# A change to a kernel

A Trainium2 kernel in raw Bass. Each change is traced through the code before it is run; then its result is given, and at the end why.

## The inputs

The reference program's inputs, by name, type and shape:

~~~text
x: float32 [512, 768]
src: int32 [8704]
dst: int32 [8704]
edge_type_3: int32 [8704]
edge_type_4: int32 [8704]
L0_gnn_W1: float32 [768, 6144]
L0_gnn_a_src1: float32 [8, 768]
L0_gnn_a_dst1: float32 [8, 768]
L0_gnn_b1: float32 [6144]
L0_gnn_W2: float32 [6144, 768]
L0_gnn_a_src2: float32 [1, 768]
L0_gnn_a_dst2: float32 [1, 768]
L0_gnn_b2: float32 [768]
L1_gnn_W1: float32 [3, 768, 768]
L1_gnn_q1: float32 [768, 4]
L1_gnn_k1: float32 [768, 4]
L1_gnn_b1: float32 [768]
L1_gnn_W2: float32 [3, 768, 768]
L1_gnn_q2: float32 [768, 1]
L1_gnn_k2: float32 [768, 1]
L1_gnn_b2: float32 [768]
L2_gnn_W1: float32 [4, 768, 768]
L2_gnn_root1: float32 [768, 768]
L2_gnn_b1: float32 [768]
L2_gnn_W2: float32 [4, 768, 768]
L2_gnn_root2: float32 [768, 768]
L2_gnn_b2: float32 [768]
L2_gnn_W3: float32 [4, 768, 768]
L2_gnn_root3: float32 [768, 768]
L2_gnn_b3: float32 [768]
L3_gnn_W1: float32 [768, 768]
L3_gnn_b1: float32 [768]
L3_gnn_W2: float32 [768, 768]
L3_gnn_b2: float32 [768]
~~~

## The kernel

This version passes the check below. Parts that the changes do not touch are left out, as marked.

~~~python
from contextlib import ExitStack
import concourse.bass as bass
import numpy as np
from concourse import mybir
F32 = mybir.dt.float32
F32R = mybir.dt.float32r
BF16 = mybir.dt.bfloat16
F16 = mybir.dt.float16
I16 = mybir.dt.int16
I32 = mybir.dt.int32
ALU = mybir.AluOpType
ACT = mybir.ActivationFunctionType
P = 128
N = 512
D = 768
E = 8704
NB = N // P
KB = D // P
HW = D // 2
HEADS0 = 8
HEADS1 = 4
REL3 = 3
REL4 = 4
CH = E // P
# ... lines 25 to 36 left out
def count_edges(nc, edges, counts, masks, flag):
    with ExitStack() as ctx:
        def sb(name, shape, dt):
            return ctx.enter_context(nc.sbuf_tensor(name, shape, dt))
        def sem(name):
            return ctx.enter_context(nc.semaphore(name))
# ... lines 43 to 45 left out
        first = sb("first", [P, CH], F32)
# ... lines 47 to 52 left out
        whole = sb("whole", [P, 2, NB, N], F32)
        sum_a = sb("sum_a", [P, 2, NB, N], F32)
        sum_b = sb("sum_b", [P, 2, NB, N], F32)
        total = sb("total", [P, NB, N], F32)
# ... lines 57 to 64 left out
        mask = src_hot[:, 4 * NB:8 * NB]
        ps = ctx.enter_context(nc.psum_tensor("count_ps", [P, 2, NB, N], F32))
# ... lines 67 to 78 left out
        scaled = sem("scaled")
# ... lines 80 to 90 left out
        turned = sem("turned")
# ... lines 92 to 159 left out
            def copy(dst, src, bias=0.0, scale=1.0):
                return nc.scalar.activation(dst, src, ACT.Copy, bias=bias, scale=scale)
# ... lines 162 to 273 left out
        def _(pe):
# ... lines 275 to 291 left out
            for t in range(4):
                for m in range(NB):
# ... lines 294 to 300 left out
                    for s in range(NB):
                        mm = nc.tensor.transpose(turned_tile(t, m)[:, s * P:(s + 1) * P],
                                                 has_edge[:, NB * t + s, m * P:(m + 1) * P], ident_b[:])
                    mm.then_inc(turned, 1)
            pe.wait_ge(most_ready, 1)
            pe.wait_ge(mask_dve, 1)
            nc.tensor.transpose(ps[0:1, 1, 0, 0:P], most[:], ident_f[:]).then_inc(turned, 1)
# ... lines 308 to 314 stand in the diff
def tile_at(h, s):
    return W_AT + 12 * h + s + 2 * max(h - 1, 0) + (2 if h and s > 5 else 0)
def result_at(h, c):
    return (tile_at(h + 1, 5) if h + 1 < HEADS1 else tile_at(h, 11)) + 1 + c
def relational_items():
    items = []
    for h in range(HEADS1):
        for s in range(REL3 * NB):
            items.append((h, s, None))
            if h and s == 5:
                items += [(h - 1, None, 0), (h - 1, None, 1)]
    return items + [(HEADS1 - 1, None, 0), (HEADS1 - 1, None, 1)]
def graph_layers(nc, x, weights, attn0, attn1, attn2, bias_cols, bias_rows, counts, masks, flag, kept, out):
    PASSES = 2 * WEIGHT_BLOCKS
    with ExitStack() as ctx:
        def sb(name, shape, dt):
            return ctx.enter_context(nc.sbuf_tensor(name, shape, dt))
        def sem(name):
            return ctx.enter_context(nc.semaphore(name))
        cols_x = sb("cols_x", [P, 2, KB, N], F32R)
        wide = [sb(f"wide{i}", [P, 2, KB * N], F32R) for i in range(3)]
        prob = sb("prob", [P, 2, NB, N], F32R)
        w_pair = sb("w_pair", [P, 2, 2, KB, HW], F32R)
        w_raw = sb("w_raw", [P, 3, 2, HW], F32)
        acc = sb("acc", [P, NB, D], F32)
        multi = sb("multi", [P, NB * D], F32)
        mask = sb("edge_mask", [P, NB, N], BF16)
        xt = sb("xt", [P, 2, N], F32)
        yt = sb("yt", [P, 2, N], F32)
        hv = sb("hv", [P, 2, HW], F32)
        v_bc = sb("v_bc", [P, N], F32)
        r_den = sb("r_den", [P, N], F32)
        q_rows = sb("q_rows", [4, N], F32R)
        ident = sb("ident", [P, P], F32)
        ones = sb("ones", [P, P], F32R)
        pick = sb("pick", [4, 2, P], F32R)
        b_cols = sb("b_cols", [P, HEADS0 * KB + KB], F32)
# ... lines 352 to 358 stand in the diff
        mx1 = sb("mx1", [P, REL3, HEADS1, NB], F32)
        uv = sb("uv", [P, 2, NB], F32)
        uv1 = sb("uv1", [P, 2, REL3, HEADS1, NB], F32)
        uvc = sb("uvc", [P, REL3, HEADS1, NB, 4], F32)
# ... lines 363 to 368 left out
        rows = [wide[i][:].rearrange("p a (m f) -> p a m f", m=NB) for i in range(3)]
        cols_y = [wide[i][:].rearrange("p a (k n) -> p a k n", k=KB) for i in (2, 1)]
        prob_sets = [prob, cols_x]
        count16 = [multi[:, 1024 * r:1024 * (r + 1)].bitcast(I16).rearrange("p (m n) -> p m n", m=NB) for r in range(3)]
        vec = multi[:, 1024:1024 + 2 * D].rearrange("p (a f) -> p a f", a=2)
        vec4 = multi[:].rearrange("p (a f) -> p a f", a=NB)
        resid = multi[:].rearrange("p (m f) -> p m f", m=NB)
        scale_bc = multi[:, 1024:].rearrange("p (r n) -> p r n", r=REL4)
        y_tiles = [yt[:, 0], yt[:, 1], multi[:, 2560:2560 + N]]
# ... lines 378 to 383 stand in the diff
        yt_row = yt[:].rearrange("p a n -> p (a n)")[:, 0:D]
        b_row = yt[:].rearrange("p a n -> p (a n)")[:, 0:D]
        xt_row = xt[:].rearrange("p a n -> p (a n)")[:, 0:D]
        ps = ctx.enter_context(nc.psum_tensor("ps", [P, 8, N], F32))
        raw_in = [sem(f"raw_in{p}") for p in range(3)]
        consts = sem("consts")
        w_high = sem("w_high")
        w_low = sem("w_low")
        prod_done = sem("prod_done")
        tile_copied = sem("tile_copied")
        rows_ready = sem("rows_ready")
# ... lines 395 to 398 left out
        misc_done = sem("misc_done")
        kc_ready = sem("kc_ready")
        uv_ready = sem("uv_ready")
        q_ready = sem("q_ready")
        vb_ready = sem("vb_ready")
        rd_done = sem("rd_done")
        max_done = sem("max_done")
# ... lines 406 to 409 left out
        x_pre = sem("x_pre")
        x_exp = sem("x_exp")
# ... lines 412 to 417 stand in the diff
        turn_done = sem("turn_done")
        turn_hi = sem("turn_hi")
# ... lines 420 to 431 left out
        vec_in = sem("vec_in")
# ... lines 433 to 437 left out
        kept_out = sem("kept_out")
        block = ctx.enter_context(nc.Block())
        @block.sync
        def _(sp):
            for p in range(3):
                sp.dma_start(w_raw[:, p], weights[0, p]).then_inc(raw_in[p], 16)
            with sp.Fori(1, PASSES) as j:
                for p in range(3):
                    sp.wait_ge(w_low, j * 3 + (p - 2))
                    sp.dma_start(w_raw[:, p], weights[bass.ds(j, 1), p]).then_inc(raw_in[p], 16)
        @block.gpsimd
        def _(pool):
            nc.gpsimd.memset(ident[:], 0.0).then_inc(consts, 1)
            nc.gpsimd.memset(ones_f, 1.0).then_inc(consts, 1)
# ... lines 452 to 464 stand in the diff
                pe.wait_ge(free, value)
                for k in range(KB):
                    if m == 0 and k % 2 == 0:
                        pe.wait_ge(w_low, j * 3 + (k // 2 + 1))
                    for a, b in ((0, 0), (0, 1), (1, 0)):
                        mm = nc.tensor.matmul(ps[:, m, 0:HW], left[:, a, k, m * P:(m + 1) * P], w_pair[:, slot_of[0], b, k, :],
                                              start=(k == 0 and a + b == 0), stop=(k == KB - 1 and a == 1))
                mm.then_inc(prod_done, 1)
            slot_of = [0]
            def turn_small(table, width):
# ... lines 475 to 482 stand in the diff
            def turn(count):
                for f in range(KB):
                    if f >= 2:
                        pe.wait_ge(turn_lo, count + f - 1)
                    for m in range(NB):
                        mm = nc.tensor.transpose(ps[:, 4 + f % 2, m * P:(m + 1) * P], acc[:, m, f * P:(f + 1) * P], ident[:])
                    mm.then_inc(turn_done, 1)
# ... lines 490 to 494 left out
            def head(h, parity, j_rows, j_out, with_next, with_last):
                if with_next:
                    for u in range(8):
# ... lines 498 to 503 left out
                        else:
                            product(j_rows + 1, m, cols_x, tile_copied, h * 8 + (8 + m + 1))
                        if u == 0:
# ... lines 507 to 536 stand in the diff
                    for a in range(2):
                        mm = nc.tensor.matmul(ps[:, 6, :], ones[:], prob[:, a, s, :], start=(s + a == 0), stop=(s + a == NB))
                mm.then_inc(misc_done, 1)
                pe.wait_ge(rows_ready, h * 8 + 8)
                for f in range(KB):
                    if with_last or f >= 2:
                        pe.wait_ge(agg_read, h * 6 + (f - 1))
                    for s in range(NB):
                        for a, b in ((0, 0), (0, 1), (1, 0)):
# ... lines 546 to 552 stand in the diff
                    slot_of[0] = n
                    if n == 0 and before is tile_copied:
# ... lines 555 to 560 stand in the diff
                if u < 4:
                    product(0, u % 4, cols_x, turn_lo, KB)
# ... lines 563 to 567 left out
                    h = i * 2 + (1 + odd)
                    head(h, 1 - odd, h * 4, h * 4 + 2, True, True)
# ... lines 570 to 576 stand in the diff
            turn_small(uvc[:, 0, 0], 4)
            pe.wait_ge(q_ready, 18)
            spread_uv()
            def row_sums(source, weights_of, first_sem, first_value, units):
# ... lines 581 to 586 left out
                for u in range(8):
# ... lines 588 to 597 left out
                    mm.then_inc(row_done, 1)
            pe.wait_ge(x_lo, 84)
            pe.wait_ge(rows_split, NB)
            row_sums(rows[0], prob, acc_added, 69, 0)
            pe.wait_ge(acc_ready, 1)
            turn(KB)
# ... lines 604 to 610 stand in the diff
            pe.wait_ge(turn_lo, 2 * KB)
            for r in range(REL3):
                for u in range(8):
                    n, m = u // 4, u % 4
                    slot_of[0] = n
                    if r == 0 and n == 0:
                        product(32, m, cols_x, row_read, 4 + m + 1)
                    else:
# ... lines 619 to 627 stand in the diff
            for g in range(2):
                if g:
                    pe.wait_ge(vb_ready, 9 + g)
                turn_uv(g)
# ... lines 632 to 638 stand in the diff
                if r == 0 and h >= 2:
                    pe.wait_ge(agg_read, 48 + 2 * (h - 1))
                    pe.wait_ge(rd_done, 8 + h - 1)
# ... lines 642 to 672 left out
            pe.wait_ge(uv_ready, 11)
            for r in range(REL3):
                if r:
                    pe.wait_ge(vb_ready, 21 + r)
                turn_small(uvc[:, r, 0], 4)
# ... lines 678 to 684 stand in the diff
            row_sums(rows[1], prob_sets[1], row_read, 13, 16)
            pe.wait_ge(x_lo, 152)
# ... lines 687 to 759 left out
        def _(act):
            def copy(dst, src):
                return nc.scalar.activation(dst, src, ACT.Copy)
            def split_high(j, slot, wait=True):
                for p in range(3):
                    act.wait_ge(raw_in[p], j * 16 + 16)
# ... lines 766 to 776 stand in the diff
            def copy_v(count):
                act.wait_ge(misc_done, count)
                copy(v_bc[:], ps[:, 6, :]).then_inc(vb_ready, 1)
            def copy_uv(count, target):
                act.wait_ge(misc_done, count)
                copy(target[0], ps[:, 7, :])
                copy(target[1], ps[:, 6, :]).then_inc(vb_ready, 1)
# ... lines 784 to 786 left out
            def elu_exponential(w, slot, y, bias, part=slice(0, P)):
                act.wait_ge(x_pre, w + 1)
                nc.scalar.activation(xt[part, slot], xt[part, slot], ACT.Exp)
                nc.scalar.activation(y[part], y[part], ACT.Identity, bias=bias).then_inc(x_exp, 1)
            def high(w, y, dst, part=slice(0, P)):
                act.wait_ge(x_mid, w + 1)
                copy(dst, y[part]).then_inc(x_hi, 1)
# ... lines 794 to 800 left out
            act.dma_start(vec, attn0[0:1].partition_broadcast(P)).then_inc(vec_in, 16)
            act.dma_start(count16[0], counts[TOTAL]).then_inc(cnt_in, 16)
            act.dma_start(mask[:], masks[0]).then_inc(mask_in, 16)
# ... lines 804 to 806 left out
            def head(h, parity, j_rows, j_out, with_next, with_last):
# ... lines 808 to 820 stand in the diff
                    act.dma_start(vec, attn0[bass.ds(h + 2, 1)].partition_broadcast(P)).then_inc(vec_in, 16)
                else:
                    copy_rows(h * 5 + 1, 2)
# ... lines 824 to 834 left out
                for f in range(KB + 1):
                    if f < KB:
                        elu_exponential(h * 10 + (4 + f), f % 2, y_tiles[f % 3], b_cols[:, bass.ds(h * KB + f, 1)])
# ... lines 838 to 844 stand in the diff
            act.wait_ge(rows_ready, 8)
            act.dma_start(vec, attn0[1:2].partition_broadcast(P)).then_inc(vec_in, 16)
# ... lines 847 to 865 left out
            def keep(layer):
                act.wait_ge(acc_ready, layer + 1)
                act.dma_start(kept, acc[:]).then_inc(kept_out, 16)
            act.wait_ge(x_lo, 84)
# ... lines 870 to 885 stand in the diff
                        copy_rows(45 + 8 * (r - 1) + u + 1, 2)
                if r:
                    act.wait_ge(max_done, 9 + 4 * r)
                    act.dma_start(mask[:], masks[1 + r]).then_inc(mask_in, 16)
# ... lines 890 to 897 stand in the diff
            def exp_item(i):
                if i < len(items):
                    h, s, c = items[i]
                    if c is None:
# ... lines 902 to 908 stand in the diff
                    if c is None:
# ... lines 910 to 916 stand in the diff
                        elif g < REL3 * HEADS1 and s % 4 == 1:
# ... lines 918 to 924 stand in the diff
                    stage(i)
            act.dma_start(acc[:, 0:2], attn2.partition_broadcast(P)).then_inc(vec_in, 16)
            act.dma_start(mask[:], masks[1]).then_inc(mask_in, 16)
# ... lines 928 to 934 stand in the diff
                        copy_rows(93 + 2 * r - 1, 2)
                    if r and u == 7:
                        act.wait_ge(max_done, 21 + r)
                        act.dma_start(mask[:], masks[1 + r]).then_inc(mask_in, 16)
# ... lines 939 to 943 left out
            for r in range(REL3):
                if r == 1:
                    act.wait_ge(x_mid, 144)
# ... lines 947 to 949 left out
                for s in range(NB + 1):
# ... lines 951 to 957 stand in the diff
            act.dma_start(cnt16, counts[0]).then_inc(cnt_in, 16)
# ... lines 959 to 1017 left out
        def _(dve):
            base, local = [0], [0]
            def mark(ins):
                local[0] += 1
                ins.then_inc(step, 1)
            def wait_steps():
                dve.wait_ge(step, base[0] + local[0])
            def wait_all_but_one():
                dve.wait_ge(step, base[0] + (local[0] - 1))
            def sub(dst, a, b):
                return nc.vector.tensor_tensor(dst, a, b, ALU.subtract)
            def add(dst, a, b):
                return nc.vector.tensor_tensor(dst, a, b, ALU.add)
            def copy(dst, src):
                return nc.vector.tensor_copy(dst, src)
            def dot(scratch, a, b, start, total):
                return nc.vector.tensor_tensor_reduce(out=scratch, in0=a, in1=b, scale=1.0, scalar=start,
                                                      op0=ALU.mult, op1=ALU.add, accum_out=total)
            def f32(ap):
                return ap.bitcast(F32)
            def turn(count, relu=False):
                for f in range(KB):
                    dve.wait_ge(turn_hi, count + f + 1)
                    if relu:
                        ins = nc.vector.scalar_tensor_tensor(cols_x[:, 1, f, :], ps[:, 4 + f % 2, :], 0.0, f32(cols_x[:, 0, f, :]),
                                                             ALU.max, ALU.subtract)
                    else:
                        ins = sub(cols_x[:, 1, f, :], ps[:, 4 + f % 2, :], f32(cols_x[:, 0, f, :]))
# ... lines 1046 to 1077 stand in the diff
            def leaky(z):
                wait_steps()
                mark(nc.vector.scalar_tensor_tensor(z, z, SLOPE, z, ALU.mult, ALU.max))
                wait_steps()
            def u_and_v(target, largest, u, v, parts):
# ... lines 1083 to 1088 left out
                mark(sub(parts[1], u, parts[0]))
                return sub(parts[3], v, parts[2])
            def exponent(w, slot, source, u, v, first=False):
# ... lines 1092 to 1102 stand in the diff
            def elu_start(w, read, slot, y, bank, bias, before, part=slice(0, P)):
                dve.wait_ge(x_lo, before)
                nc.vector.tensor_tensor(y[part], bank[part], r_den[part], ALU.mult).then_inc(agg_read, 1)
                dve.wait_ge(agg_read, read + 1)
                nc.vector.tensor_scalar(xt[part, slot], y[part], bias, 0.0, ALU.add, ALU.min).then_inc(x_pre, 1)
            def elu_end(w, slot, y, part=slice(0, P)):
                dve.wait_ge(x_exp, w + 1)
                nc.vector.scalar_tensor_tensor(y[part], xt[part, slot], -1.0, y[part],
                                               ALU.add, ALU.max).then_inc(x_mid, 1)
# ... lines 1112 to 1132 left out
            def product_tile(j, u, into_first=False):
                n, m = u // 4, u % 4
                part = slice(n * HW, (n + 1) * HW)
                dve.wait_ge(prod_done, j * 4 + (u + 1))
                if into_first:
                    copy(acc[:, m, part], ps[:, m, 0:HW]).then_inc(acc_added, 1)
                else:
                    add(acc[:, m, part], acc[:, m, part], ps[:, m, 0:HW]).then_inc(acc_added, 1)
            def prob_slot(h, parity, s, with_last=True):
# ... lines 1142 to 1148 stand in the diff
                target = al[:, parity, 1]
                maxima(h * 5 + 2, mx, h + 1, None if first else h * 10)
                mark(add(mx[:], mx[:], target))
                leaky(mx[:])
                u_and_v(target, mx[:], uv[:, 0], uv[:, 1], [uvc[:, 0, 0, :, i] for i in range(4)]).then_inc(uv_ready, 1)
            def head(h, parity, j_rows, j_out, with_next, with_last):
                if with_next:
                    dve.wait_ge(vec_in, h * 16 + 32)
                    if with_last:
                        dve.wait_ge(x_lo, h * 10)
# ... lines 1159 to 1165 stand in the diff
                dve.wait_ge(misc_done, h * 5 + 4)
                dve.wait_ge(vb_ready, h + 1)
# ... lines 1168 to 1172 left out
                dve.wait_ge(misc_done, h * 5 + 5)
                denominators(ps[:, 6, :])
                dve.wait_ge(rd_done, h + 1)
                for s in range(KB + 2):
# ... lines 1177 to 1182 left out
                    if s >= 2:
                        low(h * 10 + (4 + s - 2), y_tiles[(s - 2) % 3], cols_y[0][:, 1, s - 2, :], cols_y[0][:, 0, s - 2, :])
# ... lines 1185 to 1190 stand in the diff
            first_steps = base[0]
            with dve.Fori(0, 3) as i:
# ... lines 1193 to 1301 left out
            def relation_uv(heads):
# ... lines 1303 to 1310 left out
                for r in range(REL3):
                    ins = u_and_v(target[:, r], mx1[:, 0, span], uv1[:, 0, r, span], uv1[:, 1, r, span],
                                  [uvc[:, r, span, :, i] for i in range(4)])
                    ins.then_inc(uv_ready, 1) if r == REL3 - 1 else mark(ins)
            def scale_sources(r, heads):
                span = slice(0, heads)
# ... lines 1317 to 1341 stand in the diff
                    if s % 4 == 0:
                        dve.wait_ge(vb_ready, 10 + 3 * h + s // 4)
                    exponent(W_AT + i, i % 2, ks1[:, 0, s // 4, h, s % 4:s % 4 + 1], *uv_sets1[(3 * h + s // 4) % 2])
                else:
                    if c == 0:
                        dve.wait_ge(p_used, 12 * (h + 1))
# ... lines 1348 to 1407 stand in the diff
                        dve.wait_ge(row_read, 16)
                    read_rows(8 * r, r == 1)
# ... lines 1410 to 1561 left out
~~~

## The check

Each version is built for the chip and then run in the instruction-level simulator with its race detector on. The run must end, and the outputs must be finite and agree with the reference within bounds. A version can fail by a data race, a semaphore race, a deadlock, NaN or inf, wrong values, a read of memory that it has not written, or a refusal by the build. The simulator fills memory that was never written with NaN and refuses most reads of bytes that still belong to an earlier tile.

## Change 1, to the kernel above

~~~diff
--- before.py
+++ after.py
@@ -308,7 +308,7 @@
 WEIGHT_BLOCKS = 2 * HEADS0 + 2 * REL3 + 3 * (REL4 + 1) + 2
 B_ROW_AT = (1, 2, 5, 7)
 SD_AT = (1, 2, 4, 5)
-HEAD_STEPS = 33
+HEAD_STEPS = 17
 W_AT = 84
 PIECES = [(0, slice(0, P)), (1, slice(0, 64)), (1, slice(64, P)), (2, slice(0, P)),
           (3, slice(0, P)), (4, slice(0, 64)), (4, slice(64, P)), (5, slice(0, P))]
@@ -352,7 +352,7 @@
         al_part = sb("al_part", [P, 8, NB], F32)
         al = sb("al", [P, 2, 2, NB], F32)
         al1 = sb("al1", [P, 2, REL3, HEADS1, NB], F32)
-        kc = sb("kc", [P, NB, 2], F32)
+        kc = sb("kc", [P, HEADS1, NB, 2], F32)
         ks = sb("ks", [P, 2, 2, NB], F32)
         ks1 = sb("ks1", [P, 2, REL3, HEADS1, NB], F32)
         mx = sb("mx", [P, NB], F32)
@@ -378,6 +378,8 @@
         acc_flat = acc[:].rearrange("p m f -> p (m f)")
         uv_sets1 = [(acc_flat[:, 1024 * i:1024 * i + N], acc_flat[:, 1024 * i + N:1024 * (i + 1)]) for i in range(2)]
         uv_sets2 = [(r_den[:], v_bc[:]), tuple(mask[:, 2 * i:2 * i + 2, :].rearrange("p m n -> p (m n)").bitcast(F32) for i in range(2))]
+        row_sets = [q_rows[0:2, :], prob[0:2, 0, 0, :]]
+        y_ring = [yt[:, 0], yt[:, 1], hv[:].rearrange("p a n -> p (a n)")[:, 0:N]]
         cnt16 = mask[:].bitcast(I16)
         ones_f = xt[:, 0, 0:P]
         pick_f = yt[0:4, :, 0:P]
@@ -412,6 +414,7 @@
         x_mid = sem("x_mid")
         x_hi = sem("x_hi")
         x_lo = sem("x_lo")
+        rows_low = sem("rows_low")
         p_used = sem("p_used")
         row_done = sem("row_done")
         row_read = sem("row_read")
@@ -452,13 +455,44 @@
             pool.wait_ge(consts, 2)
             nc.gpsimd.affine_select(out=ident[:], in_=ident[:], compare_op=ALU.not_equal, fill=1.0, base=0,
                                     pattern=[[-1, P]], channel_multiplier=1).then_inc(consts, 1)
-            with pool.Fori(0, PASSES // 2) as i:
+            def low_of(dst, whole, high):
+                return nc.gpsimd.tensor_tensor(dst, whole, high.bitcast(F32), ALU.subtract)
+            def weights_low(slot, count):
+                for p in range(3):
+                    pool.wait_ge(w_high, count + (p + 1))
+                    low_of(w_pair[:, slot, 1, 2 * p:2 * p + 2, :], w_raw[:, p],
+                           w_pair[:, slot, 0, 2 * p:2 * p + 2, :]).then_inc(w_low, 1)
+            def relation_low(first_tile, first_pass):
+                for r in range(REL3):
+                    for u in range(8):
+                        n, m = u // 4, u % 4
+                        part = slice(n * HW, (n + 1) * HW)
+                        pool.wait_ge(tile_copied, first_tile + 8 * r + u + 1)
+                        low_of(rows[r][:, 1, m, part], hv[:, m % 2], rows[r][:, 0, m, part]).then_inc(rows_low, 1)
+                        if m == 3:
+                            weights_low(n, 3 * (first_pass + 2 * r + n))
+            with pool.Fori(0, 17) as i:
                 for slot in range(2):
-                    for p in range(3):
-                        pool.wait_ge(w_high, i * 6 + (3 * slot + p + 1))
-                        nc.gpsimd.tensor_tensor(w_pair[:, slot, 1, 2 * p:2 * p + 2, :], w_raw[:, p],
-                                                w_pair[:, slot, 0, 2 * p:2 * p + 2, :].bitcast(F32),
-                                                ALU.subtract).then_inc(w_low, 1)
+                    weights_low(slot, i * 6 + 3 * slot)
+            relation_low(64, 34)
+            items = relational_items()
+            for i, (h, s, c) in enumerate(items):
+                pool.wait_ge(x_hi, W_AT + i + 1)
+                if c is not None or (i and items[i - 1][2] is not None):
+                    pool.wait_ge(x_lo, W_AT + i)
+                if c is None:
+                    low_of(prob[:, 1, s % 4, :], y_ring[i % 3], prob[:, 0, s % 4, :]).then_inc(x_lo, 1)
+                else:
+                    f, part = PIECES[2 * h + c]
+                    low_of(cols_x[part, 1, f, :], y_ring[i % 3][part], cols_x[part, 0, f, :]).then_inc(x_lo, 1)
+            relation_low(88, 40)
+            for t in range(REL3 * NB):
+                r, s = t // NB, t % NB
+                pool.wait_ge(x_hi, 140 + t + 1)
+                low_of(prob_sets[r % 2][:, 1, s, :], y_ring[t % 3], prob_sets[r % 2][:, 0, s, :]).then_inc(x_lo, 1)
+            with pool.Fori(23, PASSES // 2) as i:
+                for slot in range(2):
+                    weights_low(slot, i * 6 + 3 * slot)
         @block.tensor
         def _(pe):
             def product(j, m, left, free, value):
@@ -475,8 +509,12 @@
                 for m in range(NB):
                     mm = nc.tensor.transpose(ps[0:width, 6, m * P:(m + 1) * P], table[:, m, :], ident[:])
                 mm.then_inc(misc_done, 1)
-            def spread_source():
-                nc.tensor.matmul(ps[:, 7, :], ones[0:2, :], q_rows[0:2, :], start=True, stop=True).then_inc(misc_done, 1)
+            def turn_source(h=0, into=0):
+                for m in range(NB):
+                    mm = nc.tensor.transpose(ps[0:2, 6 - 2 * into, m * P:(m + 1) * P], kc[:, h, m, :], ident[:])
+                mm.then_inc(misc_done, 1)
+            def spread_source(into=0):
+                nc.tensor.matmul(ps[:, 7 - 2 * into, :], ones[0:2, :], row_sets[into], start=True, stop=True).then_inc(misc_done, 1)
             def spread_uv():
                 nc.tensor.matmul(ps[:, 7, :], pick[:, 0, :], q_rows[:], start=True, stop=True)
                 nc.tensor.matmul(ps[:, 6, :], pick[:, 1, :], q_rows[:], start=True, stop=True).then_inc(misc_done, 1)
@@ -507,30 +545,20 @@
                             pe.wait_ge(kc_ready, h + 1)
                             if with_last:
                                 pe.wait_ge(rd_done, h)
-                            turn_small(kc, 2)
+                            turn_source()
                         elif u == 1:
                             pe.wait_ge(q_ready, h * 2 + 1)
                             if with_last:
                                 pe.wait_ge(x_pre, h * 10)
                             spread_source()
-                        elif u == 3:
+                        elif u == 4:
                             pe.wait_ge(uv_ready, h + 1)
                             turn_small(uvc[:, 0, 0], 4)
-                        elif u == 5:
+                        elif u == 6:
                             pe.wait_ge(q_ready, h * 2 + 2)
                             spread_uv()
-                else:
-                    pe.wait_ge(kc_ready, h + 1)
-                    pe.wait_ge(rd_done, h)
-                    turn_small(kc, 2)
-                    pe.wait_ge(q_ready, h * 2 + 1)
-                    spread_source()
-                    pe.wait_ge(uv_ready, h + 1)
-                    turn_small(uvc[:, 0, 0], 4)
-                    pe.wait_ge(q_ready, h * 2 + 2)
-                    spread_uv()
                 if with_last:
-                    out_product(h - 1, j_out, tile_copied if with_next else None)
+                    out_product(h - 1, j_out, tile_copied if with_next else None, None if with_next else h)
                 pe.wait_ge(x_lo, h * 10 + 4)
                 pe.wait_ge(vb_ready, h + 1)
                 for s in range(NB):
@@ -546,7 +574,7 @@
                             mm = nc.tensor.matmul(ps[:, 4 + f % 2, :], rows[parity][:, a, s, f * P:(f + 1) * P], prob[:, b, s, :],
                                                   start=(s + a + b == 0), stop=(s == NB - 1 and a == 1))
                     mm.then_inc(agg_done, 1)
-            def out_product(x_head, j, before):
+            def out_product(x_head, j, before, small_of=None):
                 pe.wait_ge(x_lo, x_head * 10 + 10)
                 for u in range(8):
                     n, m = u // 4, u % 4
@@ -555,6 +583,20 @@
                         product(j, m, cols_y[0], tile_copied, x_head * 8 + (16 + 4 + m + 1))
                     else:
                         product(j + n, m, cols_y[0], acc_added, x_head * 8 + (4 + m + 1 if n == 0 else 8 + m + 1))
+                    if small_of is not None:
+                        h = small_of
+                        if u == 0:
+                            pe.wait_ge(kc_ready, h + 1)
+                            pe.wait_ge(rd_done, h)
+                            turn_source()
+                        elif u == 1:
+                            pe.wait_ge(q_ready, h * 2 + 1)
+                            spread_source()
+                        elif u == 3:
+                            pe.wait_ge(uv_ready, h + 1)
+                            turn_small(uvc[:, 0, 0], 4)
+                            pe.wait_ge(q_ready, h * 2 + 2)
+                            spread_uv()
             pe.wait_ge(turn_lo, KB)
             for u in range(8):
                 slot_of[0] = u // 4
@@ -570,7 +612,7 @@
             head(7, 1, None, 28, False, True)
             out_product(7, 30, acc_added)
             pe.wait_ge(kc_ready, 9)
-            turn_small(kc, 2)
+            turn_source()
             pe.wait_ge(q_ready, 17)
             spread_source()
             pe.wait_ge(uv_ready, 9)
@@ -604,7 +646,7 @@
             def max_round(kc_count, q_count, part):
                 if part == 0:
                     pe.wait_ge(kc_ready, kc_count)
-                    turn_small(kc, 2)
+                    turn_source()
                 else:
                     pe.wait_ge(q_ready, q_count)
                     spread_source()
@@ -619,9 +661,16 @@
                         product(32 + 2 * r + n, m, cols_x, tile_copied, 64 + 8 * r + 4 * n - 4 + m + 1)
                     if r:
                         max_round(9 + 4 * (r - 1) + u // 2 + 1, 18 + 4 * (r - 1) + u // 2 + 1, u % 2)
+            pe.wait_ge(kc_ready, 21)
+            turn_source(0, 0)
+            turn_source(1, 1)
             for h in range(HEADS1):
-                for part in range(2):
-                    max_round(18 + h, 27 + h, part)
+                pe.wait_ge(q_ready, 27 + h)
+                if h >= 2:
+                    pe.wait_ge(max_done, 18 + h - 2)
+                spread_source(h % 2)
+                if h < 2:
+                    turn_source(h + 2, h % 2)
             def turn_uv(g):
                 turn_small(uvc[:, g % REL3, g // REL3], 4)
             pe.wait_ge(uv_ready, 10)
@@ -632,7 +681,7 @@
                 pe.wait_ge(q_ready, 31 + g)
                 spread_uv()
             pe.wait_ge(tile_copied, 88)
-            pe.wait_ge(rows_ready, 88)
+            pe.wait_ge(rows_low, 24)
             rounds = REL3 * HEADS1
             for g in range(rounds):
                 h, r = g // REL3, g % REL3
@@ -678,7 +727,7 @@
                 pe.wait_ge(q_ready, 46 + r)
                 spread_uv()
             pe.wait_ge(x_lo, 144)
-            pe.wait_ge(rows_ready, 112)
+            pe.wait_ge(rows_low, 48)
             row_sums(rows[0], prob_sets[0], tile_copied, 109, 8)
             pe.wait_ge(x_lo, 148)
             pe.wait_ge(den_read, 2)
@@ -766,11 +815,14 @@
                     if p == 0 and wait:
                         act.wait_ge(prod_done, j * 4 - 4)
                     copy(w_pair[:, slot, 0, 2 * p:2 * p + 2, :], w_raw[:, p]).then_inc(w_high, 1)
-            def copy_tile(j, m, q, first=False):
+            def copy_tile(j, m, n, q, dst, first=False, lows=None):
                 act.wait_ge(prod_done, j * 4 + (m + 1))
                 if not first:
                     act.wait_ge(rows_ready, q - 1)
-                copy(hv[:, m % 2], ps[:, m, 0:HW]).then_inc(tile_copied, 1)
+                if lows is not None and lows > 1:
+                    act.wait_ge(rows_low, lows - 1)
+                copy(hv[:, m % 2], ps[:, m, 0:HW])
+                copy(dst[:, 0, m, n * HW:(n + 1) * HW], ps[:, m, 0:HW]).then_inc(tile_copied, 1)
             def copy_rows(count, width):
                 act.wait_ge(misc_done, count)
                 copy(q_rows[0:width, :], ps[0:width, 6, :]).then_inc(q_ready, 1)
@@ -808,13 +860,14 @@
                 if with_next:
                     for u in range(8):
                         n, m = u // 4, u % 4
-                        copy_tile(j_rows + n, m, h * 8 + (8 + u))
+                        copy_tile(j_rows + n, m, n, h * 8 + (8 + u), rows[1 - parity])
                         if u == 0:
                             copy_rows(h * 5 + 1, 2)
                         elif u == 3:
                             split_high(j_rows + 2, 0)
+                        elif u == 4:
                             copy_rows(h * 5 + 3, 4)
-                        elif u == 5:
+                        elif u == 6:
                             copy_v(h * 5 + 4)
                     split_high(j_rows + 3, 1)
                     act.wait_ge(rows_ready, h * 8 + 16)
@@ -838,7 +891,7 @@
                     if f >= 1:
                         high(h * 10 + (4 + f - 1), y_tiles[(f - 1) % 3], cols_y[0][:, 0, f - 1, :])
             for u in range(8):
-                copy_tile(u // 4, u % 4, u, first=u < 2)
+                copy_tile(u // 4, u % 4, u // 4, u, rows[0], first=u < 2)
                 if u == 3:
                     split_high(2, 0)
             split_high(3, 1)
@@ -870,16 +923,16 @@
             act.dma_start(b_row, bias_rows[0:1].partition_broadcast(P)).then_inc(b_in, 16)
             act.dma_start(resid, x).then_inc(res_in, 16)
             norm(0)
+            act.dma_start(vec4, attn1[1:2].partition_broadcast(P)).then_inc(vec_in, 16)
             keep(0)
             turn(KB)
             act.wait_ge(kept_out, 16)
             act.dma_start(acc[:], attn1[0:1].partition_broadcast(P)).then_inc(vec_in, 16)
-            act.dma_start(vec4, attn1[1:2].partition_broadcast(P)).then_inc(vec_in, 16)
             act.dma_start(mask[:], masks[1]).then_inc(mask_in, 16)
             for r in range(REL3):
                 for u in range(8):
                     n, m = u // 4, u % 4
-                    copy_tile(32 + 2 * r + n, m, 64 + 8 * r + u)
+                    copy_tile(32 + 2 * r + n, m, n, 64 + 8 * r + u, rows[r], lows=8 * r + u)
                     if m == 3:
                         split_high(34 + 2 * r + n, n)
                     if r and u % 2 == 0:
@@ -890,8 +943,9 @@
             act.wait_ge(rows_ready, 88)
             for r in range(REL3):
                 act.dma_start(count16[r], counts[SLOT3 + r]).then_inc(cnt_in, 16)
-            for h in range(HEADS1):
-                copy_rows(61 + 2 * h + 1, 2)
+            for h, turned in enumerate((62, 63, 65, 67)):
+                act.wait_ge(misc_done, turned)
+                copy(row_sets[h % 2], ps[0:2, 6 - 2 * (h % 2), :]).then_inc(q_ready, 1)
             copy_rows(70, 4)
             copy_uv(71, uv_sets1[0])
             items = relational_items()
@@ -902,7 +956,7 @@
                         exponential(W_AT + i, i % 2, ks1[:, 1, s // 4, h, s % 4:s % 4 + 1])
                     else:
                         f, part = PIECES[2 * h + c]
-                        elu_exponential(W_AT + i, i % 2, y_tiles[i % 2], b_cols[part, HEADS0 * KB + f:HEADS0 * KB + f + 1], part)
+                        elu_exponential(W_AT + i, i % 2, y_ring[i % 3], b_cols[part, HEADS0 * KB + f:HEADS0 * KB + f + 1], part)
             def high_item(i):
                 if i >= 1:
                     h, s, c = items[i - 1]
@@ -910,7 +964,7 @@
                         tile = 12 * h + s
                         if tile >= NB:
                             act.wait_ge(p_used, tile - NB + 1)
-                        high(W_AT + i - 1, y_tiles[(i - 1) % 2], prob[:, 0, s % 4, :])
+                        high(W_AT + i - 1, y_ring[(i - 1) % 3], prob[:, 0, s % 4, :])
                         g = tile // 4 + 1
                         if g < REL3 * HEADS1 and s % 4 == 0:
                             copy_rows(70 + 2 * g, 4)
@@ -918,7 +972,7 @@
                             copy_uv(71 + 2 * g, uv_sets1[g % 2])
                     else:
                         f, part = PIECES[2 * h + c]
-                        high(W_AT + i - 1, y_tiles[(i - 1) % 2], cols_x[part, 0, f, :], part)
+                        high(W_AT + i - 1, y_ring[(i - 1) % 3], cols_x[part, 0, f, :], part)
             for i in range(len(items) + 1):
                 result_tile = i < len(items) and items[i][2] is not None
                 for stage in (high_item, exp_item) if result_tile else (exp_item, high_item):
@@ -928,7 +982,7 @@
             for r in range(REL3):
                 for u in range(8):
                     n, m = u // 4, u % 4
-                    copy_tile(38 + 2 * r + n, m, 88 + 8 * r + u)
+                    copy_tile(38 + 2 * r + n, m, n, 88 + 8 * r + u, rows[r], lows=24 + 8 * r + u)
                     if m == 3:
                         split_high(40 + 2 * r + n, n)
                     if r and u == 0:
@@ -951,7 +1005,7 @@
                     if s < NB:
                         exponential(140 + 4 * r + s, s % 2, ks1[:, 1, r, 0, s:s + 1])
                     if s >= 1:
-                        high(140 + 4 * r + s - 1, y_tiles[(s - 1) % 2], prob_sets[r % 2][:, 0, s - 1, :])
+                        high(140 + 4 * r + s - 1, y_ring[(4 * r + s - 1) % 3], prob_sets[r % 2][:, 0, s - 1, :])
             act.wait_ge(x_lo, 152)
             act.dma_start(b_row, bias_rows[1:2].partition_broadcast(P)).then_inc(b_in, 16)
             act.dma_start(resid, kept).then_inc(res_in, 16)
@@ -1046,32 +1100,35 @@
                     ins.then_inc(turn_lo, 1)
             def split_tile(q, m, n, dst, dots):
                 dve.wait_ge(tile_copied, q + 1)
+                if not (isinstance(q, int) and q == 0):
+                    dve.wait_ge(rows_ready, q)
                 tile = hv[:, m % 2]
                 part = slice(n * HW, (n + 1) * HW)
-                mark(copy(dst[:, 0, m, part], tile))
+                if dst is not None:
+                    sub(dst[:, 1, m, part], tile, f32(dst[:, 0, m, part]))
                 for v, (vector, total) in enumerate(dots):
                     if v >= 2:
                         wait_all_but_one()
                     if n == 0:
-                        mark(dot(yt[:, v % 2, 0:HW], tile, vector[:, part], 0.0, al_part[:, v, m:m + 1]))
+                        ins = dot(yt[:, v % 2, 0:HW], tile, vector[:, part], 0.0, al_part[:, v, m:m + 1])
                     else:
-                        mark(dot(yt[:, v % 2, 0:HW], tile, vector[:, part], al_part[:, v, m:m + 1], total[:, m:m + 1]))
-                wait_steps()
-                sub(dst[:, 1, m, part], tile, f32(dst[:, 0, m, part])).then_inc(rows_ready, 1)
-            def source_columns(term, scaled):
-                mark(nc.vector.tensor_copy(kc[:, :, 0].bitcast(F32R), term))
+                        ins = dot(yt[:, v % 2, 0:HW], tile, vector[:, part], al_part[:, v, m:m + 1], total[:, m:m + 1])
+                    ins.then_inc(rows_ready, 1) if v == len(dots) - 1 else mark(ins)
+            def source_columns(term, scaled=None, h=0):
+                high, low_part = kc[:, h, :, 0], kc[:, h, :, 1]
+                mark(nc.vector.tensor_copy(high.bitcast(F32R), term))
                 if scaled is not None:
                     nc.vector.tensor_scalar(scaled[0], term, 1.0 - SLOPE, None, ALU.mult)
                     nc.vector.tensor_scalar(scaled[1], term, SLOPE, None, ALU.mult)
                 wait_steps()
-                sub(kc[:, :, 1], term, kc[:, :, 0]).then_inc(kc_ready, 1)
-            def maxima(misc, total, done, tiles=None):
+                sub(low_part, term, high).then_inc(kc_ready, 1)
+            def maxima(misc, total, done, tiles=None, bank=7):
                 if tiles is not None:
                     dve.wait_ge(x_lo, tiles)
                 dve.wait_ge(misc_done, misc)
                 nc.vector.memset(waited[:], 0.0)
                 for m in range(NB):
-                    ins = nc.vector.tensor_tensor_reduce(out=(xt, yt)[m // 2][:, m % 2], in0=ps[:, 7, :], in1=mask[:, m, :], scale=1.0,
+                    ins = nc.vector.tensor_tensor_reduce(out=(xt, yt)[m // 2][:, m % 2], in0=ps[:, bank, :], in1=mask[:, m, :], scale=1.0,
                                                          scalar=-3.0e38, op0=ALU.add, op1=ALU.max, accum_out=total[:, m:m + 1])
                 ins.then_inc(max_done, 1)
                 dve.wait_ge(max_done, done)
@@ -1092,11 +1149,11 @@
                 if not first:
                     dve.wait_ge(x_mid, w - 1)
                 nc.vector.scalar_tensor_tensor(xt[:, slot], u, source, v, ALU.add, ALU.max).then_inc(x_pre, 1)
-            def weigh(w, slot, count, first=False):
+            def weigh(w, slot, y, count, before=None):
                 dve.wait_ge(x_exp, w + 1)
-                if not first:
-                    dve.wait_ge(x_lo, w - 1)
-                nc.vector.scalar_tensor_tensor(yt[:, slot], xt[:, slot], 1.0, count, ALU.min, ALU.mult).then_inc(x_mid, 1)
+                if before is not None:
+                    dve.wait_ge(x_lo, before)
+                nc.vector.scalar_tensor_tensor(y, xt[:, slot], 1.0, count, ALU.min, ALU.mult).then_inc(x_mid, 1)
             def low(w, y, dst, high, part=slice(0, P)):
                 dve.wait_ge(x_hi, w + 1)
                 sub(dst, y[part], f32(high)).then_inc(x_lo, 1)
@@ -1142,7 +1199,8 @@
                 if s < NB:
                     exponent(h * 10 + s, s % 2, ks[:, parity, 0, s:s + 1], ps[:, 7, :], v_bc[:], first=not with_last and s < 2)
                 if 1 <= s <= NB:
-                    weigh(h * 10 + (s - 1), (s - 1) % 2, count16[0][:, s - 1, :], first=not with_last and s <= 2)
+                    weigh(h * 10 + (s - 1), (s - 1) % 2, y_tiles[(s - 1) % 2], count16[0][:, s - 1, :],
+                          before=None if not with_last and s <= 2 else h * 10 + (s - 2))
                 if s >= 2:
                     low(h * 10 + (s - 2), y_tiles[s % 2], prob[:, 1, s - 2, :], prob[:, 0, s - 2, :])
             def small_uv(h, parity, first=False):
@@ -1159,7 +1217,9 @@
                     for u in range(8):
                         rows_tile(h + 1, 1 - parity, u)
                         if u == 2:
+                            dve.wait_ge(rows_ready, h * 8 + 11)
                             small_uv(h, parity, first=not with_last)
+                    dve.wait_ge(rows_ready, h * 8 + 16)
                     source_columns(al[:, 1 - parity, 0], (ks[:, 1 - parity, 0], ks[:, 1 - parity, 1]))
                 else:
                     small_uv(h, parity)
@@ -1185,6 +1245,7 @@
             dve.wait_ge(vec_in, 16)
             for u in range(8):
                 rows_tile(0, 0, u)
+            dve.wait_ge(rows_ready, 8)
             source_columns(al[:, 0, 0], (ks[:, 0, 0], ks[:, 0, 1]))
             head(0, 0, 2, None, True, False)
             base[0], local[0] = local[0], 0
@@ -1317,25 +1378,28 @@
                 for i, by in enumerate((1.0 - SLOPE, SLOPE)):
                     nc.vector.tensor_scalar(ks1[:, i, r, span], al1[:, 0, r, span], by, None, ALU.mult)
             dve.wait_ge(vec_in, 176)
-            dots = [None] * REL3
             for r in range(REL3):
                 for u in range(8):
                     if r and u % 2 == 0:
                         if u == 0:
                             dve.wait_ge(mask_in, 16 * (1 + r))
-                        source_columns(al1[:, 0, r - 1, u // 2], None)
-                    split_tile(64 + 8 * r + u, u % 4, u // 4, rows[r],
+                        source_columns(al1[:, 0, r - 1, u // 2])
+                    split_tile(64 + 8 * r + u, u % 4, u // 4, None,
                                [((acc if v < 4 else vec4)[:, v % 4], al1[:, v // 4, r, v % 4]) for v in range(8)])
                     if r and u % 2 == 1:
+                        dve.wait_ge(rows_ready, 64 + 8 * r + u + 1)
                         maxima(45 + 8 * (r - 1) + u + 1, mx1[:, r - 1, u // 2], 9 + 4 * (r - 1) + u // 2 + 1, 84)
+                dve.wait_ge(rows_ready, 72 + 8 * r)
                 scale_sources(r, HEADS1)
             dve.wait_ge(mask_in, 64)
             for h in range(HEADS1):
-                source_columns(al1[:, 0, 2, h], None)
-                maxima(61 + 2 * h + 2, mx1[:, 2, h], 18 + h, 84)
+                source_columns(al1[:, 0, 2, h], h=h)
+            for h, spread in enumerate((64, 66, 68, 69)):
+                maxima(spread, mx1[:, 2, h], 18 + h, 84, bank=7 - 2 * (h % 2))
             relation_uv(HEADS1)
             dve.wait_ge(cnt_in, 64)
             items = relational_items()
+            dve.wait_ge(rows_low, 24)
             def start(i):
                 h, s, c = items[i]
                 if c is None:
@@ -1348,60 +1412,47 @@
                         denominators(ps[:, 4 + h % 2, :])
                         dve.wait_ge(rd_done, 8 + h + 1)
                     f, part = PIECES[2 * h + c]
-                    elu_start(W_AT + i, 48 + 2 * h + c, i % 2, y_tiles[i % 2], ps[:, 2 * (h % 2) + c, :],
-                              b_cols[part, HEADS0 * KB + f:HEADS0 * KB + f + 1], W_AT + i - 1, part)
+                    elu_start(W_AT + i, 48 + 2 * h + c, i % 2, y_ring[i % 3], ps[:, 2 * (h % 2) + c, :],
+                              b_cols[part, HEADS0 * KB + f:HEADS0 * KB + f + 1], W_AT + i - 2, part)
             def middle(i):
                 h, s, c = items[i]
                 if c is None:
-                    weigh(W_AT + i, i % 2, count16[s // 4][:, s % 4, :])
+                    weigh(W_AT + i, i % 2, y_ring[i % 3], count16[s // 4][:, s % 4, :], before=W_AT + i - 2)
                 else:
-                    elu_end(W_AT + i, i % 2, y_tiles[i % 2], PIECES[2 * h + c][1])
-            def finish(i):
-                h, s, c = items[i]
-                if c is None:
-                    low(W_AT + i, y_tiles[i % 2], prob[:, 1, s % 4, :], prob[:, 0, s % 4, :])
-                else:
-                    f, part = PIECES[2 * h + c]
-                    low(W_AT + i, y_tiles[i % 2], cols_x[part, 1, f, :], cols_x[part, 0, f, :], part)
-            count = len(items) - 2
-            for i in range(count + 2):
-                result_tile = i < count and items[i][2] is not None
-                if i < count and not result_tile:
+                    elu_end(W_AT + i, i % 2, y_ring[i % 3], PIECES[2 * h + c][1])
+            for i in range(len(items) + 1):
+                result_tile = i < len(items) and items[i][2] is not None
+                if i < len(items) and not result_tile:
                     start(i)
-                if 1 <= i <= count:
+                if i >= 1:
                     middle(i - 1)
-                if i >= 2:
-                    finish(i - 2)
                 if result_tile:
                     start(i)
-            for stage in (start, middle, finish):
-                for c in range(2):
-                    stage(count + c)
             dve.wait_ge(vec_in, 192)
             for r in range(REL3):
                 for u in range(8):
                     if r and u == 0:
                         dve.wait_ge(mask_in, 16 * (4 + r))
-                        source_columns(al1[:, 0, r - 1, 0], None)
-                    split_tile(88 + 8 * r + u, u % 4, u // 4, rows[r], [(acc[:, v], al1[:, v, r, 0]) for v in range(2)])
+                        source_columns(al1[:, 0, r - 1, 0])
+                    split_tile(88 + 8 * r + u, u % 4, u // 4, None, [(acc[:, v], al1[:, v, r, 0]) for v in range(2)])
                     if r and u == 1:
+                        dve.wait_ge(rows_ready, 88 + 8 * r + u + 1)
                         maxima(94 + 2 * (r - 1) + 1, mx1[:, r - 1, 0], 21 + r, 140)
+                dve.wait_ge(rows_ready, 96 + 8 * r)
                 scale_sources(r, 1)
             dve.wait_ge(mask_in, 16 * 7)
-            source_columns(al1[:, 0, 2, 0], None)
+            source_columns(al1[:, 0, 2, 0])
             maxima(99, mx1[:, 2, 0], 24, 140)
             relation_uv(1)
+            dve.wait_ge(rows_low, 48)
             for r in range(REL3):
                 dve.wait_ge(vb_ready, 22 + r)
                 w0 = 140 + 4 * r
-                held = prob_sets[r % 2]
-                for s in range(NB + 2):
+                for s in range(NB + 1):
                     if s < NB:
                         exponent(w0 + s, s % 2, ks1[:, 0, r, 0, s:s + 1], *uv_sets2[r % 2])
                     if 1 <= s <= NB:
-                        weigh(w0 + s - 1, (s - 1) % 2, count16[r][:, s - 1, :])
-                    if s >= 2:
-                        low(w0 + s - 2, y_tiles[s % 2], held[:, 1, s - 2, :], held[:, 0, s - 2, :])
+                        weigh(w0 + s - 1, (s - 1) % 2, y_ring[(4 * r + s - 1) % 3], count16[r][:, s - 1, :], before=w0 + s - 3)
                 if r:
                     read_denominators((106, 107)[r - 1], r == 1)
                     if r == 2:
~~~

### Trace

1. Inventory, in diff order.
- `HEAD_STEPS` 33 to 17; `kc` gains a head dim (32 to 128 bytes); new `row_sets` (q_rows, prob) and `y_ring` (yt, yt, hv); new semaphore `rows_low`.
- GpSimd takes the low halves of relational rows, items and layer-3 probabilities, with the weight loop cut into pieces.
- PE: `turn_source`/`spread_source` into banks 6/7 or 4/5; head smalls move to u 4 and 6; head 7's smalls move inside `out_product`; the r=2 maxima rounds overlap; row waits use `rows_low`.
- ACT: `copy_tile` writes hv and the high half; `vec4` load moves ahead of `keep(0)`; new turned counts; y_ring.
- DVE: `split_tile` without per-tile `wait_steps`; new rows_ready waits; no `finish`.

2. Space. Printed tensors: cols_x 24576, wide 73728, prob 16384, w_pair 36864, w_raw 9216, acc and multi 24576, mask 4096, xt and yt 8192, hv 3072, v_bc and r_den 4096, q_rows 2048, ident, ones and pick 2048, b_cols 216, small tables about 2544 with the new kc. That is about 211656 of about 212,800 bytes. Lines 363-368 are left out, so the total is not closed; growth is 96 bytes.

3. Does 17 agree with the marks? A head tile has two dots. Old marks per tile: copy and two dots, 3. Now only v=0 marks, since v=1 does `ins.then_inc(rows_ready, 1)`. Eight tiles lose 16 marks: 33-16 = 17.

4. Do dots still order yt and al_part? Tile q waits `rows_ready` >= q, so the preceding tile's last dot is complete, and on the strict FIFO of VectorE the dots before it too. With eight dots, v=2 waits for all marks but v=1's, so v=0 has released yt slot 0; v=7 waits through v=5. The n=1 read of al_part comes four tiles later. Readers of totals wait: 8 initially, `h*8+16` in a head, `72+8*r` and `96+8*r` in relations. The maxima that overwrite yt wait too (`h*8+11`, `64+8*r+u+1`). Closed.

5. Rows high halves now come from ACT. Might PE still read the old rows? `copy_tile` waits for this tile's prod_done; MATMULs complete in program order, so the aggregate issued before that product has finished reading. PE's rows_ready wait covers the DVE `sub`, which stands ahead of the dots, and through tile_copied the ACT copy.

6. hv with GpSimd as second reader. Tile t overwrites what tile t-2 used: rows_ready >= t-1 (q-1) and `rows_low` >= lows-1. For t=2 of the first phase: rows_ready 65, rows_low 1. For t=23: rows_low 22. Both are the right counts.

7. GpSimd order against ACT. `relation_low(64, 34)` lowers tiles 0-3, then pass 34, then 4-7, then pass 35. ACT does tiles 0-3, then `split_high(34...)`. Tile 5 on ACT needs rows_low 4, met before weights. Passes: loop 0-33, then 34-39, then 40-45, then Fori from 23 gives count 138 = 3*46. No pass is missing or doubled.

8. Head smalls. PE u=4 waits uv_ready; DVE's `small_uv` follows tile 2, needing the spread at u=1 and ACT's copy at u=0. ACT's tile 4 needs rows_ready h*8+11, met before small_uv. ACT then copies misc h*5+3, and PE at u=6 spreads for `copy_v` at u=6. No cycle.

9. Head 7: could PE stall at u=4? DVE runs small_uv, then waits misc 39 and vb_ready 8. PE issues the turn at u=0, spread at u=1, and both uv steps at u=3, so misc 39 precedes u=4's wait acc_added 57. ACT's `else` copies need only those. u=0's acc_added 53 and rd_done 7 belong to head 6. Bank 7's old reader is finished by x_lo 70.

10. The r=2 maxima. misc_done is 61 before. Turn 0: 62, turn 1: 63, spread 0: 64, turn 2: 65, spread 1: 66, turn 3: 67, spread 2: 68, spread 3: 69. ACT's (62, 63, 65, 67) and DVE's (64, 66, 68, 69) agree, and uv begins at 70. Bank 6 is rewritten after q_ready 27, bank 4 after 28, bank 7 after max_done 18, bank 5 after 19. Banks 4 and 5 were released by turn_lo 2*KB. q_rows is rewritten after 65, past spread 0; the prob row after 67, past spread 1. kc_ready goes 17 to 21 with one `kc[:, h]` each. `row_sets[1]` is read under prob only after ACT wrote it (q_ready 28).

11. The y_ring. Item i writes slot i%3, last held by i-3; `before=W_AT + i - 2` means items through i-3 are lowered. Slot 2 is hv: `dve.wait_ge(rows_low, 24)` precedes it. Does elu_start lose the xt order against item i-2, its x_lo wait now being one lower? xt's last reader is DVE's own middle(i-2); elu_start then waits agg_read from a later DVE instruction, so that reader has completed.

12. Progress at the tail. i=53 is tile 47; iteration 54 runs middle(53) before start(54), whose p_used 48 needs PE and x_lo 138. ACT puts high first for result tiles; GpSimd's item 53 needs only x_hi 138 and its tile. Result items wait x_lo W_AT+i, GpSimd's own earlier work. It advances.

13. prob reuse: ACT waits p_used before its high, and GpSimd's low waits that x_hi, so PE's reads of both halves are over. The Trainium skill's GPSIMD page warns that consecutive Pool instructions do not order the cores; these pieces read nothing an earlier Pool instruction wrote, and what orders each behind the Pool instruction before it is its wait on x_lo. Operands are all SBUF, legal for GpSimd.

14. After the items, split_tile(88) overwrites yt, and ACT overwrites hv. Has GpSimd finished items 53-55? rows_low 23 says nothing here. tile 88 needs prod_done 153, a product over cols_x, whose low halves end at x_lo 140. PE's wait is in left-out lines 642-672; the printed lines do not contradict it.

15. Layer 3. t uses y_ring[t%3], `before` = 140+t-2, right for t-3; `dve.wait_ge(rows_low, 48)` guards hv. PE waits rows_low 48 and x_lo 144. ACT's guard for reusing prob at r=2 is in lines 947-949, left out; GpSimd's write follows ACT's high.

16. The `vec4` load now precedes `act.wait_ge(acc_ready, ...)`. It overwrites multi, which is resid. Does DVE still read resid? Only the ends of ACT's and DVE's norm would say, and they are left out; a norm on ACT that waits for DVE statistics taken after the residual add would order it. vec_in's total of 176 is unchanged, and DVE waits for all of it.

17. Weighing: every printed count, bank and buffer closes. The riskiest new access is hv as third ring slot, closed by `dve.wait_ge(rows_low, 24)` and, later, 48; the unclosed remainder is the earlier vec4 load, a possible race, and what steps 2, 14 and 15 leave to left-out lines. The forecast is a pass.

Verdict before the run: it passes the check (chance of passing: 77 in 100).

### Result

The version passed the check.

## Why change 1 passed

A near version was refused by the build:

~~~text
ValueError: only gpsimd can initiate dmas that cast (dtypes that differ, or float32r to float32r), but attempted to cast in_=AP(tensor=DRamTensorHandle(name='attn1', shape=VecI64([2, 4, 768]), dtype=dt.float32r, base_partition=0, manual_sbuf_range=None, manual_base_name=None, donated_from=None), offset=0, ap=[[0, 128], [3072, 1], [768, 4], [1, 768]], const_val=None, runtime_checks=(), dep_tracking_offset=None) to out=AP(tensor=SBTensorHandle(name='wide2', shape=VecI64([128, 2, 3072]), dtype=dt.float32r, base_partition=0, manual_sbuf_range=None, manual_base_name=None, donated_from=None), offset=0, ap=[[6144, 128], [768, 4], [1, 768]], const_val=None, runtime_checks=(), dep_tracking_offset=Non [cut]
~~~

From that version to this one (the hunks that bear on the fault; 6 others are left out):

~~~diff
--- before.py
+++ after.py
@@ -379,6 +379,4 @@
         uv_sets1 = [(acc_flat[:, 1024 * i:1024 * i + N], acc_flat[:, 1024 * i + N:1024 * (i + 1)]) for i in range(2)]
         uv_sets2 = [(r_den[:], v_bc[:]), tuple(mask[:, 2 * i:2 * i + 2, :].rearrange("p m n -> p (m n)").bitcast(F32) for i in range(2))]
-        vectors_r = wide[2][:].rearrange("p c (a f) -> p c a f", a=NB)
-        vectors = vectors_r.bitcast(F32)
         row_sets = [q_rows[0:2, :], prob[0:2, 0, 0, :]]
         y_ring = [yt[:, 0], yt[:, 1], hv[:].rearrange("p a n -> p (a n)")[:, 0:N]]
@@ -921,18 +923,12 @@
             act.dma_start(b_row, bias_rows[0:1].partition_broadcast(P)).then_inc(b_in, 16)
             act.dma_start(resid, x).then_inc(res_in, 16)
-            act.wait_ge(prod_done, 128)
-            for c in range(2):
-                act.dma_start(vectors_r[:, c], attn1[c:c + 1].bitcast(F32R).partition_broadcast(P)).then_inc(vec_in, 16)
             norm(0)
+            act.dma_start(vec4, attn1[1:2].partition_broadcast(P)).then_inc(vec_in, 16)
             keep(0)
             turn(KB)
+            act.wait_ge(kept_out, 16)
+            act.dma_start(acc[:], attn1[0:1].partition_broadcast(P)).then_inc(vec_in, 16)
             act.dma_start(mask[:], masks[1]).then_inc(mask_in, 16)
             for r in range(REL3):
-                if r == 1:
-                    act.wait_ge(kept_out, 16)
-                    act.dma_start(acc[:], attn1[0:1].partition_broadcast(P)).then_inc(vec_in, 16)
-                    act.dma_start(vec4, attn1[1:2].partition_broadcast(P)).then_inc(vec_in, 16)
-                if r == 2:
-                    act.wait_ge(rows_ready, 80)
                 for u in range(8):
                     n, m = u // 4, u % 4
~~~

The place nearest to breaking is how the attention vectors reach SBUF. `split_tile` reads them in `[((acc if v < 4 else vec4)[:, v % 4], al1[:, v // 4, r, v % 4]) for v in range(8)]`, and ACT loads them with `act.dma_start(vec4, attn1[1:2].partition_broadcast(P))` and `act.dma_start(acc[:], attn1[0:1].partition_broadcast(P))`. `acc` and `multi`, of which `vec4` is a view, are `F32` tensors, and `attn1` enters without a bitcast, so the copies are plain.

The near version issued those two loads only at `r == 1` and before them loaded `vectors_r`, a view of the `F32R` tensor `wide[2]`, from `attn1[c:c + 1].bitcast(F32R)`, also by `act.dma_start`. The message names that pair, attn1 as float32r into wide2 as float32r, and refuses it: only gpsimd may start a DMA that casts, "float32r to float32r" included. The DMA page states the same: a float32r source is read as float32, so a float32r destination always casts, which only the GpSimd queue does. The bitcast made both dtypes agree, but the destination was still float32r, and that alone counts as a cast.

The `acc` load overwrites what `keep(0)` sends out, so it stands behind `act.wait_ge(kept_out, 16)`. The `vec4` load overwrites `resid` and stands behind `norm(0)`, whose lines are left out; the race detector found nothing there. No run on a chip is shown.

The trace in hindsight. Recounted: 33 - 16 = 17 steps, turns and spreads 62 to 69, `rows_low` 1 and 22, 138 = 3*46, x_lo 138 and 140, and 211656 printed bytes. Steps 10 and 11 carried most of the forecast: they closed the two-bank maxima rounds and the three-slot ring, hv included. The trace never tested the dtype of the moved `attn1` load, the rule that stopped the near version; step 16 asked only about order. Steps 2, 14, 15 and 16 rested partly on left-out lines. The pass settles that space suffices and, in the simulator, that yt, hv, prob and `resid` are reused without a detected race.

To carry over. When a DMA issued from ACT is moved or retargeted, compare both dtypes after every bitcast: per the DMA page a float32r destination always casts, even from float32r, and only GpSimd may issue it. Then find the wait that frees the overwritten buffer, as `kept_out` does for `acc`.
